# A change to a kernel

A Trainium2 kernel in raw Bass. Each change is traced through the code before it is run; then its result is given, and at the end why.

## The inputs

From the reference program:

~~~python
kernel_name = 'mk_decoder_postln_d1_seqx_r8_446e17'
~~~

The reference program's inputs, by name, type and shape:

~~~text
x: float32 [4, 256, 512]
ctx_4096: float32 [4, 1601, 512]
L0_attn_Wq: float32 [512, 512]
L0_attn_bq: float32 [512]
L0_attn_Wk: float32 [512, 512]
L0_attn_bk: float32 [512]
L0_attn_Wv: float32 [512, 512]
L0_attn_bv: float32 [512]
L0_attn_Wo: float32 [512, 512]
L0_attn_bo: float32 [512]
L0_xattn_Wq: float32 [512, 4096]
L0_xattn_bq: float32 [4096]
L0_xattn_Wkv: float32 [512, 2048]
L0_xattn_bkv: float32 [2048]
L0_xattn_Wo: float32 [4096, 512]
L0_xattn_bo: float32 [512]
L0_ffn_base_W: float32 [512, 512]
L0_ffn_gate_W: float32 [28, 512]
L0_ffn_lora_A: float32 [28, 8, 512]
L0_ffn_lora_B: float32 [28, 512, 8]
~~~

## The kernel

This version passes the check below. Parts that the changes do not touch are left out, as marked.

~~~python
from contextlib import ExitStack
import numpy as np
import concourse.bass as bass
from concourse import mybir
F32 = mybir.dt.float32
F32R = mybir.dt.float32r
BF16 = mybir.dt.bfloat16
U32 = mybir.dt.uint32
ALU = mybir.AluOpType
ACT = mybir.ActivationFunctionType
AX = mybir.AxisListType
P = 128
B, S, D = 4, 256, 512
DC = D // P
TB = S // P
NH, DH = 32, 16
HB = P // DH
NM = NH // HB
XH, XKV, XD = 32, 8, 128
G = XH // XKV
NP = XKV // 2
LK = 1601
KT = (LK + P - 1) // P
LAST = LK - (KT - 1) * P
LKP = LK + 1
# ... lines 26 to 28 left out
GA = NE + ER
EPS = 1e-5
NEG = -1.0e30
XSCALE = 1.0 / float(np.sqrt(XD))
SSCALE = 1.0 / float(np.sqrt(DH))
# ... lines 34 to 93 stand in the diff
             ("q", NHD * p + 2, 0), ("q", NHD * p + 3, 0), ("k", 2 * p + 1, 0)]
            + [("q", NHD * p + n, 0) for n in range(4, NHD)] + [("o", NHD * p + n, 0) for n in range(NHD)]]
W_N = len(W_PIECES)
W_AT = {w: i for i, w in enumerate(W_PIECES)}
SA_RAW = ["c", "w", "c", "w", "c", "w", "c"]
SA_W = SA_RAW.count("w")
HEAD_W = 3
def raw_at(b, m, i):
    if b == 0:
        return m * len(SA_RAW) + i
    return NM * len(CTX_PIECES) * b + W_N + m * len(CTX_PIECES) + i
def raw_of_weight(k):
# ... lines 106 to 114 stand in the diff
    return 2 * (i % 4) + i // 4
def late_first(rows):
    return rows.rearrange("p (a n) -> p a n", a=2)[:, ::-1, :]
def at(turn, per_turn, n):
    return turn * per_turn + (per_turn + n)
def build(nc, x, x_t, ctx_t, ws, wso, wk_in, wv_in, wq_in, wo_in, bo_s, bo_x, wb, wga, wlb, rope, consts, wk2, wv2, wq2, wo2, out, nb=B):
    with ExitStack() as ctx:
        def sb(name, shape, dt=F32, stack=ctx):
            return stack.enter_context(nc.sbuf_tensor(name, shape, dt))
        def sem(name):
            return ctx.enter_context(nc.semaphore(name))
        cst = sb("cst", [P, C_N])
# ... lines 127 to 142 left out
        ident = cst[:, C_ID:C_ID + P]
# ... lines 144 to 182 left out
        kh = sb("kh", [P, LKP], F32R)
        kl = sb("kl", [P, LKP], F32R)
        qh = sb("qh", [P, G, S], F32R)
# ... lines 186 to 192 stand in the diff
        oh = sb("oh", [P, 4, S], F32R)
# ... lines 194 to 210 stand in the diff
        raw_free, split_hi = sem("raw_free"), sem("split_hi")
        bias_ok, f_res = (sem(n) for n in ("bias_ok", "f_res"))
        ln, ln_sd, xt_ps, xt_ok, xl_ok = (sem(n) for n in ("ln", "ln_sd", "xt_ps", "xt_ok", "xl_ok"))
        f_mm, f_base, f_v, f_e, f_t, f_tc, f_o = (sem(n) for n in ("f_mm", "f_base", "f_v", "f_e", "f_t", "f_tc", "f_o"))
        wqk_ld, wv_ld, wo1_ld, s_qk, s_sw, s_vp = (sem(n) for n in ("wqk_ld", "wv_ld", "wo1_ld", "s_qk", "s_sw", "s_vp"))
        s_qkb, s_rope, s_v, s_vz = (sem(n) for n in ("s_qkb", "s_rope", "s_v", "s_vz"))
        s_qm, s_sc, s_mx, s_exp, s_rs, s_pn = (sem(n) for n in ("s_qm", "s_sc", "s_mx", "s_exp", "s_rs", "s_pn"))
        s_tp, s_ptc, s_pv, s_ot, s_y, s_res = (sem(n) for n in ("s_tp", "s_ptc", "s_pv", "s_ot", "s_y", "s_res"))
# ... lines 219 to 234 stand in the diff
            return b * NHI + HIGH_AT[job_] + 1
        block = ctx.enter_context(nc.Block())
        @block.sync
        def _(sp):
            sp.dma_start(cst[:, :], consts).then_inc(c_ld, 16)
# ... lines 240 to 256 left out
            def load_weight(k):
                kind, i, c = W_PIECES[k]
                src = {"k": wk_in, "v": wv_in, "q": wq_in, "o": wo_in}[kind]
                load_raw(raw_of_weight(k), src[i, :, c * 512:(c + 1) * 512], 512)
# ... lines 261 to 271 left out
            def load_k(t, kv):
                if t < nb * NP:
                    kept(t // NP, "k", 2 * (t % NP) + kv, 0)
                    sp.dma_start(wk[:, :, :, :].bitcast(F32), wk2[2 * (t % NP) + kv].rearrange("p e (c n) -> p e c n", c=DC)).then_inc(wk_ld, 16)
            def load_v(t):
                if t < nb * NP:
                    kept(t // NP, "v", t % NP, 1)
                    sp.dma_start(wvx[:, :, :, :].bitcast(F32), wv2[t % NP].rearrange("p e (c n) -> p e c n", c=DC)).then_inc(wvx_ld, 16)
            def load_q(n):
                if n < nb * NHB:
                    kept(n // NHB, "q", n % NHB, 0)
                    sp.dma_start(wq[:, n % 2, :, :, :].bitcast(F32),
                                 wq2[n % NHB].rearrange("p e (c n) -> p e c n", c=DC)).then_inc(wq_ld[n % 2], 16)
            def load_o(k):
                if k < nb * NHB // 2:
                    i = k % (NHB // 2)
                    kept(k // (NHB // 2), "o", 2 * i + 1, 0)
                    sp.dma_start(wo[:, :, :, :].bitcast(F32), wo2[2 * i:2 * i + 2].rearrange("n p e d -> p n e d")).then_inc(wo_ld, 16)
# ... lines 290 to 292 left out
            for b in range(nb):
                for m in range(NM):
# ... lines 295 to 301 left out
                    for k in range(len(CTX_PIECES)):
                        load_context(b, m, k, raw_at(b, m, 2 * k if b == 0 else k))
                        if b == 0:
                            if k:
                                store_weight(m * SA_W + k - 1)
                            if k < SA_W:
                                load_weight(m * SA_W + k)
                if b == 0:
                    load_k(0, 0)
# ... lines 311 to 349 stand in the diff
                sp.wait_ge(job, (b + 1) * NJ)
                load_o((b + 1) * NHB // 2)
# ... lines 352 to 362 left out
        def _(pool):
# ... lines 364 to 381 left out
            def split_weight(k):
                r = raw_of_weight(k)
                pool.wait_ge(raw_ld[r % 2], 16 * (r // 2 + 1))
                if k:
                    pool.wait_ge(w_st, 32 * k)
# ... lines 387 to 398 stand in the diff
                pool.wait_ge(oh_ok, 2 * n + 1)
                nc.gpsimd.tensor_copy(oh[:, n % 4, :], o).then_inc(oh_ok, 1)
                pool.wait_ge(oh_ok, 2 * n + 2)
                nc.gpsimd.tensor_tensor(ol[:, n % 4, :], o, oh[:, n % 4, :], ALU.subtract).then_inc(ot_ok, 1)
            for b in range(nb):
# ... lines 404 to 406 left out
                for m in range(NM):
                    for k in range(len(CTX_PIECES)):
                        ctx_low_part(b, m, k, raw_at(b, m, 2 * k if b == 0 else k))
                        if b == 0 and k < SA_W:
                            split_weight(m * SA_W + k)
# ... lines 412 to 430 stand in the diff
                act.wait_ge(ln, at(b, 3 * N_LN, N_LN * k + 4))
                nc.scalar.activation(rstd[:, :], mv[:, :, 1], ACT.Sqrt, bias=cst[:, C_EPS:C_EPS + 1]).then_inc(ln_sd, 1)
# ... lines 433 to 439 left out
            for b in range(nb):
# ... lines 441 to 491 left out
                        act.wait_ge(raw_ld[r % 2], 16 * (r // 2 + 1))
                        high_part(ctxh[:, m, a:z], raw[:, r % 2, 0:z - a])
# ... lines 494 to 528 stand in the diff
                job_high("K", 0, 1)
# ... lines 530 to 555 stand in the diff
                nc.scalar.activation(e21[:, :], dv21[:, :], ACT.Exp).then_inc(f_e, 1)
                for tb in range(TB):
                    act.wait_ge(f_t, at(b, TB, tb + 1))
                    for k, n in enumerate((P, ER - P)):
                        nc.scalar.activation(hgt[0:n, tb, k, :], pv[0:n, tb, k * P:(k + 1) * P], ACT.Copy).then_inc(f_tc, 1)
                deviation(b, 2)
# ... lines 562 to 569 stand in the diff
                def done(n):
                    dve.wait_ge(ln, at(b, 3 * N_LN, N_LN * k + n))
                for tb in range(TB):
                    summed(tb)
                    nc.vector.bn_stats(stats[:, tb, :], xres[:, tb, :]).then_inc(ln, 1)
                done(2)
                for tb in range(TB):
                    nc.vector.bn_aggr(mv[:, tb, :], stats[:, tb, :]).then_inc(ln, 1)
                between()
                dve.wait_ge(ln_sd, at(b, 3, k + 1))
                nc.vector.reciprocal(rstd[:, :], rstd[:, :]).then_inc(ln, 1)
                done(5)
                for tb in range(TB):
                    nc.vector.tensor_scalar(xres[:, tb, :], xres[:, tb, :], mv[:, tb, 0:1], rstd[:, tb:tb + 1],
                                            ALU.subtract, ALU.mult).then_inc(ln, 1)
            for b in range(nb):
# ... lines 586 to 647 left out
                for tb in range(TB):
                    dve.wait_ge(s_y, at(b, 2, tb + 1))
# ... lines 650 to 661 stand in the diff
                    if kind == "K":
                        kv, j = divmod(i, len(KCH))
                        a, n = KCH[j]
                        nc.vector.scalar_tensor_tensor(kl[:, a:a + n], src[:, 0:n],
                                                       cst[:, 2 * p + C_BK + kv:2 * p + C_BK + kv + 1],
                                                       kh[:, a:a + n], ALU.add, ALU.subtract).then_inc(freed, 1)
                    elif kind == "Q":
                        h = p * NHD + i
                        nc.vector.scalar_tensor_tensor(ql[:, h % G, :], src[:, 0:S], cst[:, C_BQ + h:C_BQ + h + 1],
                                                       qh[:, h % G, :], ALU.add, ALU.subtract).then_inc(freed, 1)
                    else:
# ... lines 673 to 701 stand in the diff
                for tb in range(TB):
                    dve.wait_ge(xt_ok, at(b, 4, tb + 1))
                    nc.vector.tensor_tensor(xl[:, :, tb * P:(tb + 1) * P], mx[:, tb, :].rearrange("p (c n) -> p c n", c=DC),
# ... lines 705 to 739 stand in the diff
                    fv[0] += 1
                def last():
# ... lines 742 to 777 left out
                for tb in range(TB):
                    nc.vector.tensor_tensor(xres[:, tb, :], xres[:, tb, :], bank[tb][:, :], ALU.add).then_inc(f_res, 1)
                layernorm(b, 2, lambda tb: dve.wait_ge(f_res, at(b, TB, tb + 1)))
# ... lines 781 to 787 stand in the diff
            def mm(dst, lhs, rhs, first, final):
                return nc.tensor.matmul(dst, lhs, rhs, start=first, stop=final)
# ... lines 790 to 795 left out
            for b in range(nb):
# ... lines 797 to 869 left out
                pe.wait_ge(s_ot, at(b * NM + (NM - 1), 1, 1))
                pe.wait_ge(wo1_ld, at(b, 16, 16))
                for tb in range(TB):
                    for m in range(NM):
                        last = mm(mx[:, tb, :], ots[:, m, tb * P:(tb + 1) * P], wos[:, m, 0:D], m == 0, m == NM - 1)
# ... lines 875 to 896 stand in the diff
                        kv, j = divmod(i, len(KCH))
                        if j == 0:
                            pe.wait_ge(wk_ld, 16 * (2 * (b * NP + p) + kv + 1))
                        a, n = KCH[j]
                        for c in range(DC):
                            mm(dst[:, 0:n], wk[:, 0, c, :], ctxh[:, c, a:a + n], c == 0, False)
                            mm(dst[:, 0:n], wk[:, 0, c, :], ctxl[:, c, a:a + n], False, False)
                            last = mm(dst[:, 0:n], wk[:, 1, c, :], ctxh[:, c, a:a + n], False, c == DC - 1)
# ... lines 905 to 913 left out
                    elif kind == "V":
# ... lines 915 to 917 left out
                        for c in range(DC):
# ... lines 919 to 921 left out
                            last = mm(dst[0:n, 0:2 * P], ctxl[:, c, keys], wvx[:, 0, c, :], False, c == DC - 1)
                    else:
# ... lines 924 to 926 left out
                        pe.wait_ge(ot_ok, at(n + 1, 1, 1))
                        rows = slice(tb * P, (tb + 1) * P)
                        for e in range(2):
                            o = (n + e) % 4
                            mm(dst[:, :], oh[:, o, rows], wo[:, e, 0, :], e == 0, False)
# ... lines 932 to 995 stand in the diff
                pe.wait_ge(f_ld, at(b, 48, 48))
                pe.wait_ge(xt_ok, at(b, 4, 4))
                for tb in range(TB):
                    rows = slice(tb * P, (tb + 1) * P)
                    for c in range(DC):
                        last = mm(mx[:, tb, 0:GA], xt[:, c, rows], wgat[:, c, :], c == 0, c == DC - 1)
# ... lines 1002 to 1029 left out
def lay_out(i):
# ... lines 1031 to 1035 left out
        rows = slice(m * P, (m + 1) * P)
        for k, (w, bias) in enumerate(kinds):
# ... lines 1038 to 1059 left out
    consts = np.zeros((P, C_N), np.float32)
    consts[:, C_ID:C_ID + P] = np.eye(P)
    consts[:, C_SW:C_SW + P] = np.eye(P)[np.arange(P) ^ 1]
    consts[:, C_HM:C_HM + HB] = np.arange(P)[:, None] // DH == np.arange(HB)
# ... lines 1064 to 1069 stand in the diff
    again = lambda v: c(np.concatenate([v, v[:1]]))
    return dict(
# ... lines 1072 to 1078 left out
~~~

## The check

Each version is built for the chip and then run in the instruction-level simulator with its race detector on. The run must end, and the outputs must be finite and agree with the reference within bounds. A version can fail by a data race, a semaphore race, a deadlock, NaN or inf, wrong values, a read of memory that it has not written, or a refusal by the build. The simulator fills memory that was never written with NaN and refuses most reads of bytes that still belong to an earlier tile.

## Change 1, to the kernel above

~~~diff
--- before.py
+++ after.py
@@ -34,60 +34,55 @@
 KCH = [(0, 400), (400, 400), (800, 400), (1200, 402)]
 CTX_PIECES = [(0, 400), (400, 800), (800, 1200), (1200, LK)]
 CTX_N = DC * len(CTX_PIECES)
-RING = 3
-PH = 3
+RING = 2
+PH = 4
 NHD = 2 * G
 NHB = NP * NHD
 NSL = (KT + 1) // 2
-SP_AT = ((112, 0, 400), (512, 400, 400), (1136, 800, 400), (1536, 1200, 402))
-PAIR_AT = ((112, 0, 800), (1136, 800, 801))
-S_SLOT = {0: ((0, 0),), 1: ((0, 1),), 3: ((1, 0), (1, 1))}
-EXP_SLOT = {2: 0, 5: 1}
-FIRST_JOBS = [("K", 0, 0), ("K", 0, 1), ("K", 0, 2), ("K", 0, 3), ("Q", 0, 0)] + [("V", 0, i) for i in range(5)] \
-    + [("Q", 0, 1)] + [("V", 0, i) for i in range(5, KT)]
+KEYS = [[(i, LAST if i == KT - 1 else P) for i in (2 * s, 2 * s + 1) if i < KT] for s in range(NSL)]
+SCORE, SHIFT, EXP, LOW, VALUE = -13, -4, -3, -2, 0
+MAX_TURN, MAX_COL, MAX_ROW, SUM_COL, SUM_ROW, HEAD_SUM, HEAD_END = -6, -5, -4, 5, 6, 7, 8
+SLOTS = range(SCORE, NSL * NHB + HEAD_END)
+def slot_of(g, start):
+    h, s = divmod(g - start, NSL)
+    return [(h, s)] if 0 <= h < NHB else []
+def head_of(g, start):
+    h, s = divmod(g - start, NSL)
+    return [h] if s == 0 and 0 <= h < NHB else []
+FIRST_JOBS = [("K", 0, 0), ("K", 0, 1), ("K", 0, 2), ("K", 0, 3), ("Q", 0, 0)]
 LAST_JOBS = [("O", NP - 1, 6), ("O", NP - 1, 7)]
-def slot_jobs(h, s):
-    p, n = divmod(h, NHD)
-    jobs = []
-    if n == 0 and p:
-        jobs += [("V", p, i) for i in (2 * s, 2 * s + 1) if i < KT]
-    if s == 2 and h + 2 < NHB:
-        jobs.append(("Q",) + divmod(h + 2, NHD))
-    if n % G == 2 and s >= 3:
-        if n == 2:
-            jobs.append(("K", p, 4 + s - 3))
-        elif p + 1 < NP:
-            jobs.append(("K", p + 1, s - 3))
-    if n % 2 and h >= 3 and s in (4, 5):
-        q, m = divmod(h - 3, NHD)
-        jobs.append(("O", q, m + s - 4))
+O_SLOTS = [(3, 3, 5), (2, 5, 6), (2, 5, 6), (3, 1, 3)]
+def jobs_by_slot():
+    jobs = {g: [] for g in SLOTS}
+    for i in range(KT):
+        jobs[SCORE + i].append(("V", 0, i))
+    for p in range(1, NP):
+        for i in range(KT):
+            jobs[NSL * (NHD * p - 1) + 1 + i * 10 // 12].append(("V", p, i))
+    for c in range(1, XKV):
+        for j, (head, s) in enumerate(((-3, 4), (-3, 5), (-3, 6), (-2, 1))):
+            jobs[NSL * (G * c + head) + s].append(("K", c // 2, c % 2 * len(KCH) + j))
+    for h in range(1, NHB):
+        jobs[NSL * h + SCORE - 6].append(("Q",) + divmod(h, NHD))
+    for k in range(NHB // 2 - 1):
+        after, *slots = O_SLOTS[k % 4]
+        for tb, s in enumerate(slots):
+            jobs[NSL * (2 * k + after) + s].append(("O", k // 4, 2 * (k % 4) + tb))
     return jobs
-def ring_uses():
-    at_ring = {("job",) + j: i for i, j in enumerate(FIRST_JOBS)}
-    for h in range(NHB):
-        for s in range(NSL):
-            at_ring["turn", h, s] = len(at_ring)
-            if s == 1 and h:
-                at_ring["rden", h - 1] = len(at_ring)
-            for j in slot_jobs(h, s):
-                at_ring[("job",) + j] = len(at_ring)
-    at_ring["rden", NHB - 1] = len(at_ring)
-    for j in LAST_JOBS:
-        at_ring[("job",) + j] = len(at_ring)
-    return at_ring
-RING_AT = ring_uses()
-NRING = len(RING_AT)
-JOB_AT = {use[1:]: i for i, use in enumerate(u for u in RING_AT if u[0] == "job")}
+JOBS = jobs_by_slot()
+JOB_AT = {j: i for i, j in enumerate(FIRST_JOBS + [j for g in SLOTS for j in JOBS[g]] + LAST_JOBS)}
 NJ = len(JOB_AT)
 HIGH_AT = {j: i for i, j in enumerate(j for j in JOB_AT if j[0] != "O")}
 NHI = len(HIGH_AT)
 assert NJ == NP * (2 * len(KCH) + KT + 2 * NHD)
-FIRST_SCORES = {("Q", 0, 0): 0, ("V", 0, 4): 1}
-FIRST_EXP = {("V", 0, 1): 0, ("V", 0, 6): 1}
-def slot_keys(s):
-    return [(i, LAST if i == KT - 1 else P) for i in (2 * s, 2 * s + 1) if i < KT]
-C_ID, C_HM, C_IOTA, C_EPS, C_BK, C_BV, C_BQ, C_SW, C_EO = 0, 128, 136, 164, 165, 173, 181, 213, 341
-C_N = C_EO + 2
+def chunk_of(s):
+    return min(min(LK, 2 * P * (s + 1)) - 1, LK - 2) // KCH[0][1]
+def last_slot_of(j):
+    a, n = KCH[j]
+    return min(a + n - 1, LK - 1) // (2 * P)
+PIECE_SLOTS = (0, 2, 4)
+C_ID, C_HM, C_IOTA, C_EPS, C_BK, C_BV, C_BQ, C_SW, C_EO, C_TAIL, C_ONE = 0, 128, 136, 164, 165, 173, 181, 213, 341, 343, 344
+C_N = C_ONE + 1
 W_QK = 2 * D + 2
 W_PIECES = [w for p in range(NP) for w in
             [("k", 2 * p, 0), ("q", NHD * p, 0), ("q", NHD * p + 1, 0), ("v", p, 0), ("v", p, 1),
@@ -106,9 +101,6 @@
     if k < NM * SA_W:
         return raw_at(0, k // SA_W, 2 * (k % SA_W) + 1)
     return NM * len(SA_RAW) + k - NM * SA_W
-def head_pieces(h):
-    first = NM * SA_W + HEAD_W * h
-    return range(min(first, W_N), min(first + HEAD_W, W_N))
 NSH = NM * HB
 QUAD_AT = {0: 0, 3: 1}
 def head(i):
@@ -186,7 +178,7 @@
         ql = sb("ql", [P, G, S], F32R)
         vh = sb("vh", [P, KT, 2 * P], F32R)
         vl = sb("vl", [P, KT, 2 * P], F32R)
-        pbuf = sb("pbuf", [P, 2, TB, LKP])
+        kept_s = sb("kept_s", [P, 2, KT, S])
         ph = sb("ph", [P, PH, 512], F32R)
         pl = sb("pl", [P, PH, 512], F32R)
         orw = sb("orw", [P, 2, S])
@@ -194,17 +186,17 @@
         ol = sb("ol", [P, 4, S], F32R)
         xh = sb("xh", [P, DC, S], F32R)
         xl = sb("xl", [P, DC, S], F32R)
-        mneg = sb("mneg", [P, 2, TB, 2])
-        mb = sb("mb", [P, 2, TB])
-        sums = sb("sums", [P, 2, TB, 2])
-        ssum = sb("ssum", [P, 2, TB])
-        rs = sb("rs", [P, 2, TB])
-        bank = [ctx.enter_context(nc.psum_tensor(f"bank{i}", [P, 512], F32)) for i in range(RING)]
+        mrow = sb("mrow", [P, 2, S])
+        mxa = sb("mxa", [P, 2 * S])
+        sua = sb("sua", [P, 2 * S])
+        mcol = sb("mcol", [P, TB])
+        rs = sb("rs", [P, TB])
+        bank = [ctx.enter_context(nc.psum_tensor(f"bank{i}", [P, 512], F32)) for i in range(3)]
         sp4 = ctx.enter_context(nc.psum_tensor("sp4", [P, 4, 512], F32))
         dn = ctx.enter_context(nc.psum_tensor("dn", [P, 512], F32))
-        spf = sp4[:, :, :].rearrange("p a n -> p (a n)")
         mx, pv = sp4[:, 0:2, :], sp4[:, 2:4, :]
         pj, s_bank, s_turn = bank[0], [bank[1][:, :], bank[2][:, :], mx[:, 0, :], mx[:, 1, :], pv[:, 0, :]], pv[:, 1, :]
+        sbank, pbank, mbank = [bank[2][:, :], sp4[:, 0, :]], [sp4[:, 1, :], sp4[:, 2, :]], sp4[:, 3, :]
         c_ld, c_set, phase, passed = (sem(n) for n in ("c_ld", "c_set", "phase", "passed"))
         x_ld, xt_ld, rp_ld, f_ld, stored = (sem(n) for n in ("x_ld", "xt_ld", "rp_ld", "f_ld", "stored"))
         raw_ld = [sem(f"raw_ld{n}") for n in range(2)]
@@ -219,16 +211,17 @@
         wk_ld, wvx_ld, wo_ld, w_hi, w_st = (sem(n) for n in ("wk_ld", "wvx_ld", "wo_ld", "w_hi", "w_st"))
         wq_ld = [sem(f"wq_ld{n}") for n in range(2)]
         job, job_hi, freed = sem("job"), sem("job_hi"), sem("freed")
-        sc_mm, mx_ok, mb_ok, exp_ok, rs_ok = (sem(n) for n in ("sc_mm", "mx_ok", "mb_ok", "exp_ok", "rs_ok"))
-        tr_mm, hi_ok, pv_mm, rd_mm, oc_ok, oh_ok, ot_ok = (sem(n) for n in ("tr_mm", "hi_ok", "pv_mm", "rd_mm", "oc_ok", "oh_ok", "ot_ok"))
+        sc_mm, cp_ok, mx_ok, tm_mm, mc_ok, mr_mm, mr_ok = (sem(n) for n in ("sc_mm", "cp_ok", "mx_ok", "tm_mm", "mc_ok", "mr_mm", "mr_ok"))
+        sb_ok, ph_ok, pr_ok, pl_ok, su_ok, sx_mm, rs_ok = (sem(n) for n in ("sb_ok", "ph_ok", "pr_ok", "pl_ok", "su_ok", "sx_mm", "rs_ok"))
+        pv_mm, rd_mm, oc_ok, nm_ok, oh_ok, ot_ok = (sem(n) for n in ("pv_mm", "rd_mm", "oc_ok", "nm_ok", "oh_ok", "ot_ok"))
         N_CONST = 2 * 16
         N_ROPE = 6
         N_LN = 7
         N_FV = 7 + 4 + 2 * TB + 1 + TB
-        def ring(b, *use):
-            return b * NRING + RING_AT[use]
-        def ring_bank(b, *use):
-            return bank[ring(b, *use) % RING]
+        def ring(b, *job_):
+            return b * NJ + JOB_AT[job_]
+        def ring_bank(b, *job_):
+            return bank[ring(b, *job_) % RING]
         def jobs_to(b, *job_):
             return b * NJ + JOB_AT[job_] + 1
         def high_to(b, *job_):
@@ -311,39 +304,38 @@
                     load_q(0)
                     load_q(1)
                     load_v(0)
-                sp.wait_ge(job, jobs_to(b, "K", 0, 3))
-                load_k(b * NP, 1)
-                for n in range(2):
-                    sp.wait_ge(job, jobs_to(b, "Q", 0, n))
-                    load_q(b * NHB + n + 2)
-                for h in range(NHB):
-                    p, n = divmod(h, NHD)
-                    if b == 0:
-                        pieces = head_pieces(h)
-                        for k in pieces:
-                            if k == pieces[0]:
-                                load_weight(k)
-                            if k < pieces[-1]:
-                                load_weight(k + 1)
+                def used(j):
+                    kind, p, i = j
+                    if kind == "K" and i % len(KCH) == len(KCH) - 1:
+                        c = 2 * p + i // len(KCH) + 1
+                        sp.wait_ge(job, jobs_to(b, *j))
+                        load_k(b * NP + c // 2, c % 2)
+                    elif kind == "Q":
+                        sp.wait_ge(job, jobs_to(b, *j))
+                        load_q(b * NHB + p * NHD + i + 2)
+                    elif kind == "O" and i % 2:
+                        sp.wait_ge(job, jobs_to(b, *j))
+                        load_o((b * NHB + p * NHD + i + 1) // 2)
+                for j in FIRST_JOBS:
+                    used(j)
+                for g in SLOTS:
+                    h, s = divmod(g, NSL)
+                    if b == 0 and 0 <= h < NHB and s in PIECE_SLOTS:
+                        k = NM * SA_W + HEAD_W * h + PIECE_SLOTS.index(s)
+                        if k == NM * SA_W:
+                            load_weight(k)
+                        if k + 1 < W_N:
+                            load_weight(k + 1)
+                        if k < W_N:
                             store_weight(k)
-                        if h == 2:
-                            load_o(0)
-                    if h + 2 < NHB:
-                        sp.wait_ge(job, jobs_to(b, "Q", *divmod(h + 2, NHD)))
-                        load_q(b * NHB + h + 4)
-                    if n == 4:
-                        sp.wait_ge(job, jobs_to(b, "V", p, KT - 1))
-                        load_v(b * NP + p + 1)
-                    if n == 2:
-                        sp.wait_ge(job, jobs_to(b, "K", p, 7))
-                        load_k(b * NP + p + 1, 0)
-                    if n == 6 and p + 1 < NP:
-                        sp.wait_ge(job, jobs_to(b, "K", p + 1, 3))
-                        load_k(b * NP + p + 1, 1)
-                    if n % 2 and h >= 3:
-                        sp.wait_ge(job, jobs_to(b, "O", (h - 3) // NHD, (h - 3) % NHD + 1))
-                        load_o((b * NHB + h - 3) // 2 + 1)
-                sp.wait_ge(sc_mm, at((b + 1) * NHB - 1, 4, 4))
+                    if b == 0 and (h, s) == (2, 0):
+                        load_o(0)
+                    if 0 <= h < NHB and h % NHD == 4 and s == 6:
+                        sp.wait_ge(job, jobs_to(b, "V", h // NHD, KT - 1))
+                        load_v(b * NP + h // NHD + 1)
+                    for j in JOBS[g]:
+                        used(j)
+                sp.wait_ge(sc_mm, (b + 1) * NHB * NSL)
                 sp.dma_start(wgat[:, :, :], wga).then_inc(f_ld, 16)
                 sp.dma_start(wbt[:, :, :], wb).then_inc(f_ld, 16)
                 sp.dma_start(wlbt[:, :, :], wlb).then_inc(f_ld, 16)
@@ -387,12 +379,19 @@
                 nc.gpsimd.tensor_copy(hib[:, :], raw[:, r % 2, :]).then_inc(w_hi, 1)
                 pool.wait_ge(w_hi, k + 1)
                 nc.gpsimd.tensor_tensor(lob[:, :], raw[:, r % 2, :], hib[:, :], ALU.subtract).then_inc(raw_free, 1)
+            def shift_scores(b, h, s):
+                n = b * NHB + h
+                i, z = 2 * s, 2 * s + len(KEYS[s])
+                pool.wait_ge(mr_ok, n + 1)
+                pool.wait_ge(cp_ok, n * NSL + s + 1)
+                nc.gpsimd.tensor_tensor(kept_s[:, n % 2, i:z, :], kept_s[:, n % 2, i:z, :],
+                                        mrow[:, n % 2, :].unsqueeze(1).broadcast_to([P, z - i, S]), ALU.subtract).then_inc(sb_ok, 1)
             def finish_head(b, h):
                 n = b * NHB + h
                 p, kv = h // NHD, h % NHD // G
                 bias = cst[:, 2 * p + C_BV + kv:2 * p + C_BV + kv + 1]
                 o = orw[:, n % 2, :]
-                pool.wait_ge(freed, ring(b, "rden", h) + RING + 1)
+                pool.wait_ge(nm_ok, n + 1)
                 if n >= 4:
                     pool.wait_ge(job, jobs_to((n - 4) // NHB, "O", *divmod((n - 4) % NHB | 1, NHD)))
                 nc.gpsimd.tensor_scalar(o, o, bias, None, ALU.add).then_inc(oh_ok, 1)
@@ -412,19 +411,23 @@
                 pool.wait_ge(xt_ps, at(b, 2 * TB, TB))
                 for tb in range(TB):
                     nc.gpsimd.tensor_tensor(xres[:, tb, :], xres[:, tb, :], box[:, :], ALU.add).then_inc(bias_ok, 1)
-                for h in range(NHB):
-                    if b == 0:
-                        for k in head_pieces(h):
+                for g in SLOTS:
+                    for h, s in slot_of(g, SHIFT):
+                        shift_scores(b, h, s)
+                    for h in head_of(g, HEAD_END):
+                        finish_head(b, h)
+                    h, s = divmod(g, NSL)
+                    if b == 0 and 0 <= h < NHB and s in PIECE_SLOTS:
+                        k = NM * SA_W + HEAD_W * h + PIECE_SLOTS.index(s)
+                        if k < W_N:
                             split_weight(k)
-                    if h:
-                        finish_head(b, h - 1)
                 finish_head(b, NHB - 1)
                 pool.wait_ge(job, (b + 1) * NJ)
                 nc.gpsimd.memset(vx[:, :, :, :], 0.0).then_inc(s_vz, 1)
         @block.scalar
         def _(act):
             for s_, n in ((ln_sd, 3), (xt_ok, 4), (f_e, 1), (f_tc, 4), (s_exp, 2 * HB), (s_ptc, HB), (s_ot, 1), (s_qkb, 2), (s_v, 2),
-                          (exp_ok, 4), (hi_ok, NSL), (oc_ok, 1)):
+                          ):
                 act.sem_inc(s_, n)
             act.wait_ge(c_ld, N_CONST)
             def deviation(b, k):
@@ -494,35 +497,57 @@
                 take_heads(NM - 1)
                 def job_high(kind, p, i):
                     act.wait_ge(job, jobs_to(b, kind, p, i))
-                    src = ring_bank(b, "job", kind, p, i)
+                    src = ring_bank(b, kind, p, i)
                     done = (job_hi, 1)
                     if kind == "K":
                         kv, j = divmod(i, len(KCH))
                         a, n = KCH[j]
-                        act.wait_ge(sc_mm, at(b * NHB + p * NHD + kv * G - 1, 4, 4))
+                        if b or p or kv:
+                            act.wait_ge(sc_mm, (b * NHB + p * NHD + kv * G - 1) * NSL + last_slot_of(j) + 1)
                         nc.scalar.activation(kh[:, a:a + n], src[:, 0:n], ACT.Identity,
                                              bias=cst[:, 2 * p + C_BK + kv:2 * p + C_BK + kv + 1]).then_inc(*done)
                     elif kind == "Q":
                         h = p * NHD + i
                         if b * NHB + h >= G:
-                            act.wait_ge(sc_mm, at(b * NHB + h - G, 4, 4))
+                            act.wait_ge(sc_mm, (b * NHB + h - G + 1) * NSL)
                         nc.scalar.activation(qh[:, h % G, :], src[:, 0:S], ACT.Identity,
                                              bias=cst[:, C_BQ + h:C_BQ + h + 1]).then_inc(*done)
                     elif kind == "V":
                         n = LAST if i == KT - 1 else P
-                        act.wait_ge(pv_mm, at(b * NHB + p * NHD - 1, NSL, i // 2 + 1))
+                        if b or p:
+                            act.wait_ge(pv_mm, (b * NHB + p * NHD - 1) * NSL + i // 2 + 1)
                         nc.scalar.activation(vh[0:n, i, :], src[0:n, 0:2 * P], ACT.Copy).then_inc(*done)
-                def exponentials(h, tb):
-                    n = b * NHB + h
-                    act.wait_ge(mb_ok, at(n, TB, tb + 1))
-                    for pair, (col, key, w) in enumerate(PAIR_AT):
-                        nc.scalar.activation(pbuf[:, n % 2, tb, key:key + w], spf[:, col:col + w], ACT.Exp,
-                                             bias=mb[:, n % 2, tb:tb + 1], scale=XSCALE,
-                                             accum_out=sums[:, n % 2, tb, pair:pair + 1]).then_inc(exp_ok, 1)
+                def keep_scores(h, s):
+                    n = b * NHB + h
+                    k = n * NSL + s
+                    src, dst = sbank[k % 2], kept_s[:, n % 2, 2 * s:2 * s + len(KEYS[s]), :].rearrange("p t q -> p (t q)")
+                    act.wait_ge(sc_mm, k + 1)
+                    if s == NSL - 1:
+                        nc.scalar.activation(dst, src[:, 0:S], ACT.Identity, bias=cst[:, C_TAIL:C_TAIL + 1]).then_inc(cp_ok, 1)
+                    else:
+                        nc.scalar.activation(dst, src[:, :], ACT.Copy).then_inc(cp_ok, 1)
+                def keep_max(h):
+                    n = b * NHB + h
+                    act.wait_ge(mr_mm, n + 1)
+                    if n >= 2:
+                        act.wait_ge(sb_ok, (n - 1) * NSL)
+                    nc.scalar.activation(mrow[:, n % 2, :], mbank[:, 0:S], ACT.Copy).then_inc(mr_ok, 1)
+                def exponentials(h, s):
+                    n = b * NHB + h
+                    k, cols = n * NSL + s, S * len(KEYS[s])
+                    src = kept_s[:, n % 2, 2 * s:2 * s + len(KEYS[s]), :].rearrange("p t q -> p (t q)")
+                    act.wait_ge(sb_ok, k + 1)
+                    if k >= PH:
+                        act.wait_ge(pv_mm, k - PH + 1)
+                    nc.scalar.activation(ph[:, k % PH, 0:cols], src, ACT.Exp, scale=XSCALE).then_inc(ph_ok, 1)
+                    if k >= 2:
+                        act.wait_ge(su_ok, k - 1)
+                    nc.scalar.activation(pbank[k % 2][:, 0:cols], src, ACT.Exp, scale=XSCALE).then_inc(pr_ok, 1)
                 def take_heads_sum(h):
                     n = b * NHB + h
-                    act.wait_ge(pv_mm, at(n, NSL, NSL))
-                    act.wait_ge(ot_ok, at(n, 1, -1))
+                    act.wait_ge(pv_mm, (n + 1) * NSL)
+                    if n >= 2:
+                        act.wait_ge(ot_ok, n)
                     nc.scalar.activation(orw[:, n % 2, :], dn[:, 0:S], ACT.Copy).then_inc(oc_ok, 1)
                 job_high("K", 0, 0)
                 deviation(b, 0)
@@ -530,26 +555,19 @@
                 job_high("K", 0, 2)
                 copy_xt(b, 0, xh)
                 job_high("K", 0, 3)
-                for j in FIRST_JOBS[4:]:
-                    job_high(*j)
-                    if j in FIRST_EXP:
-                        exponentials(0, FIRST_EXP[j])
-                for h in range(NHB):
-                    for s in range(NSL):
-                        k = (b * NHB + h) * NSL + s
-                        rows, cols = slot_keys(s)[0][1], S * len(slot_keys(s))
-                        act.wait_ge(tr_mm, at(k, 1, 1) + NSL - 1)
-                        act.wait_ge(pv_mm, at(k, 1, 1 - PH) + NSL - 1)
-                        nc.scalar.activation(ph[0:rows, k % PH, 0:cols], ring_bank(b, "turn", h, s)[0:rows, 0:cols],
-                                             ACT.Copy).then_inc(hi_ok, 1)
-                        if s == 1 and h:
-                            take_heads_sum(h - 1)
-                        if h + 1 < NHB and s in EXP_SLOT:
-                            exponentials(h + 1, EXP_SLOT[s])
-                        for j in slot_jobs(h, s):
-                            if j[0] != "O":
-                                job_high(*j)
-                take_heads_sum(NHB - 1)
+                job_high("Q", 0, 0)
+                for g in SLOTS:
+                    for h in head_of(g, HEAD_SUM):
+                        take_heads_sum(h)
+                    for h, s in slot_of(g, SCORE):
+                        keep_scores(h, s)
+                    for h in head_of(g, MAX_ROW):
+                        keep_max(h)
+                    for h, s in slot_of(g, EXP):
+                        exponentials(h, s)
+                    for j in JOBS[g]:
+                        if j[0] != "O":
+                            job_high(*j)
                 deviation(b, 1)
                 copy_xt(b, 1, xt)
                 act.wait_ge(f_v, at(b, N_FV, 7))
@@ -562,8 +580,7 @@
         @block.vector
         def _(dve):
             for s_, n in ((ln, 3 * N_LN), (f_res, TB), (f_v, N_FV), (s_rope, N_ROPE), (s_qm, 2), (s_mx, 2 * HB), (s_rs, HB),
-                          (s_pn, 2 * HB), (s_res, 2), (xl_ok, 2), (freed, RING), (mx_ok, 4), (mb_ok, TB),
-                          (rs_ok, 2)):
+                          (s_pn, 2 * HB), (s_res, 2), (xl_ok, 2), (freed, RING)):
                 dve.sem_inc(s_, n)
             dve.wait_ge(c_ld, N_CONST)
             def layernorm(b, k, summed, between=lambda: None):
@@ -650,12 +667,12 @@
                     dve.wait_ge(s_res, at(b, 2, tb - 1))
                     nc.vector.tensor_tensor(xres[:, tb, :], xres[:, tb, :], mx[:, tb, :], ALU.add).then_inc(s_res, 1)
                 def job_low(kind, p, i):
-                    src = ring_bank(b, "job", kind, p, i)
+                    src = ring_bank(b, kind, p, i)
                     if kind == "O":
                         tb = i % 2
                         dve.wait_ge(job, jobs_to(b, kind, p, i))
                         if p or i >= 2:
-                            dve.wait_ge(freed, ring(b, "job", kind, *divmod(p * NHD + i - 2, NHD)) + RING + 1)
+                            dve.wait_ge(freed, ring(b, kind, *divmod(p * NHD + i - 2, NHD)) + RING + 1)
                         nc.vector.tensor_tensor(xres[:, tb, :], xres[:, tb, :], src[:, :], ALU.add).then_inc(freed, 1)
                         return
                     dve.wait_ge(job_hi, high_to(b, kind, p, i))
@@ -673,29 +690,51 @@
                         n = LAST if i == KT - 1 else P
                         nc.vector.tensor_tensor(vl[0:n, i, :], src[0:n, 0:2 * P], vh[0:n, i, :],
                                                 ALU.subtract).then_inc(freed, 1)
-                def reduce_pair(h, tb, pair):
-                    n = b * NHB + h
-                    dve.wait_ge(sc_mm, at(n, 4, 2 * tb + pair + 1))
-                    col, _, w = PAIR_AT[pair]
-                    nc.vector.tensor_reduce(mneg[:, n % 2, tb, pair:pair + 1], spf[:, col:col + w], AX.X, ALU.max,
-                                            negate=True).then_inc(mx_ok, 1)
-                def exponent_bias(h, tb):
-                    n = b * NHB + h
-                    dve.wait_ge(mx_ok, at(n, 4, 2 * tb + 2))
-                    nc.vector.tensor_scalar(mb[:, n % 2, tb:tb + 1], mneg[:, n % 2, tb, 0:1], mneg[:, n % 2, tb, 1:2], XSCALE,
-                                            ALU.min, ALU.mult).then_inc(mb_ok, 1)
+                def maximum(h, s):
+                    n = b * NHB + h
+                    k, cols = n * NSL + s, S * len(KEYS[s])
+                    dve.wait_ge(cp_ok, k + 1)
+                    if s == 1:
+                        dve.wait_ge(tm_mm, n)
+                        last = kept_s[:, n % 2, 0:2, :].rearrange("p t q -> p (t q)")
+                    else:
+                        dve.wait_ge(mx_ok, n * (NSL - 1) + s - 1)
+                        last = mxa[:, 0:cols]
+                    if s == NSL - 1:
+                        nc.vector.tensor_tensor(mxa[0:LAST, 0:cols], sbank[k % 2][0:LAST, 0:cols], mxa[0:LAST, 0:cols],
+                                                ALU.max).then_inc(mx_ok, 1)
+                    else:
+                        nc.vector.tensor_tensor(mxa[:, 0:cols], sbank[k % 2][:, 0:cols], last, ALU.max).then_inc(mx_ok, 1)
+                def row_maxima(h):
+                    n = b * NHB + h
+                    dve.wait_ge(tm_mm, n + 1)
+                    dve.wait_ge(mr_mm, n)
+                    nc.vector.tensor_reduce(mcol[:, :], mbank.rearrange("p (a n) -> p a n", a=TB), AX.X, ALU.max).then_inc(mc_ok, 1)
+                def low_and_sum(h, s):
+                    n = b * NHB + h
+                    k, cols = n * NSL + s, S * len(KEYS[s])
+                    src = pbank[k % 2][:, 0:cols]
+                    dve.wait_ge(pr_ok, k + 1)
+                    dve.wait_ge(ph_ok, k + 1)
+                    if k >= PH:
+                        dve.wait_ge(pv_mm, k - PH + 1)
+                    nc.vector.tensor_tensor(pl[:, k % PH, 0:cols], src, ph[:, k % PH, 0:cols], ALU.subtract).then_inc(pl_ok, 1)
+                    if s == 0:
+                        dve.wait_ge(sx_mm, n)
+                        nc.vector.tensor_copy(sua[:, 0:cols], src).then_inc(su_ok, 1)
+                    else:
+                        dve.wait_ge(su_ok, k)
+                        nc.vector.tensor_tensor(sua[:, 0:cols], src, sua[:, 0:cols], ALU.add).then_inc(su_ok, 1)
                 def row_reciprocals(h):
                     n = b * NHB + h
-                    dve.wait_ge(exp_ok, at(n, 4, 4))
-                    nc.vector.tensor_reduce(ssum[:, n % 2, :], sums[:, n % 2, :, :], AX.X, ALU.add).then_inc(rs_ok, 1)
-                    dve.wait_ge(rs_ok, at(n, 2, 1))
-                    nc.vector.reciprocal(rs[:, n % 2, :], ssum[:, n % 2, :]).then_inc(rs_ok, 1)
+                    dve.wait_ge(sx_mm, n + 1)
+                    dve.wait_ge(rd_mm, n)
+                    nc.vector.reciprocal(rs[:, :], mbank[:, 0:TB]).then_inc(rs_ok, 1)
                 def normalize(h):
                     n = b * NHB + h
-                    dve.wait_ge(oc_ok, at(n, 1, 1))
-                    dve.wait_ge(rd_mm, at(n, 1, 1))
-                    nc.vector.tensor_tensor(orw[:, n % 2, :], ring_bank(b, "rden", h)[:, 0:S], orw[:, n % 2, :],
-                                            ALU.mult).then_inc(freed, 1)
+                    dve.wait_ge(oc_ok, n + 1)
+                    dve.wait_ge(rd_mm, n + 1)
+                    nc.vector.tensor_tensor(orw[:, n % 2, :], mbank[:, S:2 * S], orw[:, n % 2, :], ALU.mult).then_inc(nm_ok, 1)
                 layernorm(b, 0, lambda tb: dve.wait_ge(s_res, at(b, 2, tb + 1)), lambda: job_low("K", 0, 0))
                 job_low("K", 0, 1)
                 job_low("K", 0, 2)
@@ -705,35 +744,24 @@
                                             xh[:, :, tb * P:(tb + 1) * P], ALU.subtract).then_inc(xl_ok, 1)
                 job_low("K", 0, 3)
                 dve.wait_ge(bias_ok, at(b, 2 * TB, 2 * TB))
-                for j in FIRST_JOBS[4:]:
-                    job_low(*j)
-                    if j in FIRST_SCORES:
-                        tb = FIRST_SCORES[j]
-                        reduce_pair(0, tb, 0)
-                        reduce_pair(0, tb, 1)
-                        exponent_bias(0, tb)
-                for h in range(NHB):
-                    for s in range(NSL):
-                        k = (b * NHB + h) * NSL + s
-                        rows, cols = slot_keys(s)[0][1], S * len(slot_keys(s))
-                        dve.wait_ge(hi_ok, at(k, 1, 1) + NSL - 1)
-                        nc.vector.tensor_tensor(pl[0:rows, k % PH, 0:cols], ring_bank(b, "turn", h, s)[0:rows, 0:cols],
-                                                ph[0:rows, k % PH, 0:cols], ALU.subtract).then_inc(freed, 1)
-                        if s == 1 and h:
-                            normalize(h - 1)
-                        if h + 1 < NHB:
-                            for tb, pair in S_SLOT.get(s, ()):
-                                reduce_pair(h + 1, tb, pair)
-                                if pair == 1:
-                                    exponent_bias(h + 1, tb)
-                        for j in slot_jobs(h, s):
-                            job_low(*j)
-                        if s == 1:
-                            row_reciprocals(h)
-                normalize(NHB - 1)
+                job_low("Q", 0, 0)
+                for g in SLOTS:
+                    for j in JOBS.get(g - 1, ()):
+                        job_low(*j)
+                    for h, s in slot_of(g, LOW):
+                        low_and_sum(h, s)
+                    for h in head_of(g, MAX_COL):
+                        row_maxima(h)
+                    for h in head_of(g, SUM_COL):
+                        row_reciprocals(h)
+                    for h in head_of(g, HEAD_SUM):
+                        normalize(h)
+                    for h, s in slot_of(g, SCORE):
+                        if s:
+                            maximum(h, s)
                 for j in LAST_JOBS:
                     job_low(*j)
-                layernorm(b, 1, lambda tb: dve.wait_ge(freed, ring(b, "job", "O", NP - 1, NHD - 2 + tb) + RING + 1))
+                layernorm(b, 1, lambda tb: dve.wait_ge(freed, ring(b, "O", NP - 1, NHD - 2 + tb) + RING + 1))
                 fv = [0]
                 def step(ins):
                     ins.then_inc(f_v, 1)
@@ -781,7 +809,7 @@
         @block.tensor
         def _(pe):
             for s_, n in ((xt_ps, 4), (f_mm, TB), (f_base, 1), (f_t, TB), (f_o, TB), (s_qk, 2), (s_sw, 2), (s_vp, 1), (s_sc, HB), (s_tp, HB), (s_pv, HB),
-                          (s_y, 2), (sc_mm, 4), (tr_mm, NSL), (pv_mm, NSL), (rd_mm, 1)):
+                          (s_y, 2)):
                 pe.sem_inc(s_, n)
             pe.wait_ge(c_ld, N_CONST)
             pe.wait_ge(c_set, 6)
@@ -875,22 +903,50 @@
                     last.then_inc(s_y, 1)
                 pe.wait_ge(s_res, at(b, 2, 2))
                 pe.wait_ge(raw_free, raw_at(b, NM - 1, 3 if b else len(SA_RAW) - 1) + 1)
-                def scores(h, tb, pair):
+                def scores(h, s):
                     n = b * NHB + h
                     p = h // NHD
-                    pe.wait_ge(exp_ok, at(n, 4, 2 * tb + pair - 1))
-                    pe.wait_ge(freed, ring(b, "job", "Q", p, h % NHD) + RING + 1)
+                    k = n * NSL + s
+                    if k >= 2:
+                        a, z = divmod(k - 2, NSL)
+                        pe.wait_ge(cp_ok, k - 1)
+                        pe.wait_ge(mx_ok, a * (NSL - 1) + z)
+                    pe.wait_ge(freed, ring(b, "Q", p, h % NHD) + RING + 1)
                     if h % G == 0:
-                        pe.wait_ge(freed, ring(b, "job", "K", p, h % NHD // G * len(KCH) + 2 * pair + 1) + RING + 1)
-                    q = slice(tb * P, (tb + 1) * P)
-                    for col, key, w in SP_AT[2 * pair:2 * pair + 2]:
-                        dst = spf[:, col:col + w]
-                        mm(dst, qh[:, h % G, q], kh[:, key:key + w], True, False)
-                        mm(dst, ql[:, h % G, q], kh[:, key:key + w], False, False)
-                        last = mm(dst, qh[:, h % G, q], kl[:, key:key + w], False, True)
+                        pe.wait_ge(freed, ring(b, "K", p, h % NHD // G * len(KCH) + chunk_of(s)) + RING + 1)
+                    for e, (i, w) in enumerate(KEYS[s]):
+                        dst, keys = sbank[k % 2][0:w, e * S:(e + 1) * S], slice(i * P, i * P + w)
+                        mm(dst, kh[:, keys], qh[:, h % G, :], True, False)
+                        mm(dst, kh[:, keys], ql[:, h % G, :], False, False)
+                        last = mm(dst, kl[:, keys], qh[:, h % G, :], False, True)
                     last.then_inc(sc_mm, 1)
+                def turn_maxima(h):
+                    n = b * NHB + h
+                    pe.wait_ge(mx_ok, (n + 1) * (NSL - 1))
+                    if n >= 2:
+                        pe.wait_ge(nm_ok, n - 1)
+                    for tb in range(TB):
+                        for e in range(2):
+                            col = (2 * tb + e) * P
+                            last = nc.tensor.transpose(mbank[:, col:col + P], mxa[:, e * S + tb * P:e * S + (tb + 1) * P], ident)
+                    last.then_inc(tm_mm, 1)
+                def spread_maxima(h):
+                    n = b * NHB + h
+                    pe.wait_ge(mc_ok, n + 1)
+                    for tb in range(TB):
+                        last = nc.tensor.transpose(mbank[:, tb * P:(tb + 1) * P], mcol[:, tb:tb + 1].broadcast_to([P, P]), ident)
+                    last.then_inc(mr_mm, 1)
+                def sum_rows(h):
+                    n = b * NHB + h
+                    pe.wait_ge(su_ok, (n + 1) * NSL)
+                    pe.wait_ge(mr_ok, n + (2 if h + 1 < NHB else 1))
+                    for tb in range(TB):
+                        for e in range(2):
+                            last = mm(mbank[:, tb:tb + 1], sua[:, e * S + tb * P:e * S + (tb + 1) * P], cst[:, C_ONE:C_ONE + 1],
+                                      e == 0, e == 1)
+                    last.then_inc(sx_mm, 1)
                 def run_job(kind, p, i):
-                    r = ring(b, "job", kind, p, i)
+                    r = ring(b, kind, p, i)
                     dst = bank[r % RING]
                     pe.wait_ge(freed, r + 1)
                     if kind == "K":
@@ -932,64 +988,47 @@
                             mm(dst[:, :], ol[:, o, rows], wo[:, e, 0, :], False, False)
                             last = mm(dst[:, :], oh[:, o, rows], wo[:, e, 1, :], False, e == 1)
                     last.then_inc(job, 1)
-                def turn_weights(h, s):
-                    n, r = b * NHB + h, ring(b, "turn", h, s)
-                    pe.wait_ge(freed, r + 1)
-                    pe.wait_ge(exp_ok, at(n, 4, 3 if s < 3 else 4))
-                    for e, (i, w) in enumerate(slot_keys(s)):
-                        for tb in range(TB):
-                            col = e * S + tb * P
-                            last = nc.tensor.transpose(bank[r % RING][0:w, col:col + P],
-                                                       pbuf[:, n % 2, tb, i * P:i * P + w], ident)
-                    last.then_inc(tr_mm, 1)
                 def weigh(h, s):
                     n, kv = b * NHB + h, h % NHD // G
-                    k = (n * NSL + s) % PH
+                    k = n * NSL + s
                     if s == 0:
-                        pe.wait_ge(oc_ok, at(n, 1, 0))
-                    pe.wait_ge(freed, ring(b, "turn", h, s) + RING + 1)
+                        pe.wait_ge(oc_ok, n)
+                    pe.wait_ge(pl_ok, k + 1)
                     if h % NHD == 0:
-                        pe.wait_ge(freed, ring(b, "job", "V", h // NHD, slot_keys(s)[-1][0]) + RING + 1)
+                        pe.wait_ge(freed, ring(b, "V", h // NHD, KEYS[s][-1][0]) + RING + 1)
                     dst, w = dn[:, 0:S], slice(kv * P, (kv + 1) * P)
-                    for e, (i, r) in enumerate(slot_keys(s)):
+                    for e, (i, r) in enumerate(KEYS[s]):
                         cols = slice(e * S, (e + 1) * S)
-                        mm(dst, vh[0:r, i, w], ph[0:r, k, cols], i == 0, False)
-                        mm(dst, vh[0:r, i, w], pl[0:r, k, cols], False, False)
-                        last = mm(dst, vl[0:r, i, w], ph[0:r, k, cols], False, i == KT - 1)
+                        mm(dst, vh[0:r, i, w], ph[0:r, k % PH, cols], i == 0, False)
+                        mm(dst, vh[0:r, i, w], pl[0:r, k % PH, cols], False, False)
+                        last = mm(dst, vl[0:r, i, w], ph[0:r, k % PH, cols], False, i == KT - 1)
                     last.then_inc(pv_mm, 1)
                 def spread_reciprocals(h):
-                    n, r = b * NHB + h, ring(b, "rden", h)
-                    pe.wait_ge(freed, r + 1)
-                    pe.wait_ge(rs_ok, at(n, 2, 2))
+                    n = b * NHB + h
+                    pe.wait_ge(rs_ok, n + 1)
                     for tb in range(TB):
-                        last = nc.tensor.transpose(bank[r % RING][:, tb * P:(tb + 1) * P],
-                                                   rs[:, n % 2, tb:tb + 1].broadcast_to([P, P]), ident)
+                        last = nc.tensor.transpose(mbank[:, S + tb * P:S + (tb + 1) * P], rs[:, tb:tb + 1].broadcast_to([P, P]), ident)
                     last.then_inc(rd_mm, 1)
                 for j in FIRST_JOBS[0:3]:
                     run_job(*j)
                 transpose_x(b, 0)
                 for j in FIRST_JOBS[3:]:
                     run_job(*j)
-                    if j in FIRST_SCORES:
-                        for pair in range(2):
-                            scores(0, FIRST_SCORES[j], pair)
-                for h in range(NHB):
-                    for s in range(NSL):
-                        turn_weights(h, s)
-                        if s >= 2:
-                            weigh(h, s - 2)
-                        elif h:
-                            weigh(h - 1, NSL - 2 + s)
-                        if s == 1 and h:
-                            spread_reciprocals(h - 1)
-                        if h + 1 < NHB:
-                            for tb, pair in S_SLOT.get(s, ()):
-                                scores(h + 1, tb, pair)
-                        for j in slot_jobs(h, s):
-                            run_job(*j)
-                weigh(NHB - 1, NSL - 2)
-                weigh(NHB - 1, NSL - 1)
-                spread_reciprocals(NHB - 1)
+                for g in SLOTS:
+                    for h, s in slot_of(g, SCORE):
+                        scores(h, s)
+                    for h in head_of(g, MAX_ROW):
+                        spread_maxima(h)
+                    for h in head_of(g, SUM_ROW):
+                        spread_reciprocals(h)
+                    for j in JOBS[g]:
+                        run_job(*j)
+                    for h, s in slot_of(g, VALUE):
+                        weigh(h, s)
+                    for h in head_of(g, MAX_TURN):
+                        turn_maxima(h)
+                    for h in head_of(g, SUM_COL):
+                        sum_rows(h)
                 for j in LAST_JOBS:
                     run_job(*j)
                 transpose_x(b, 1)
@@ -1064,6 +1103,8 @@
     consts[:, C_EO:C_EO + 2] = np.arange(P)[:, None] // DH % 2 == np.arange(2)
     consts[:, C_IOTA:C_IOTA + NE] = np.arange(NE)
     consts[:, C_EPS] = EPS
+    consts[LAST:, C_TAIL] = NEG
+    consts[:, C_ONE] = 1.0
     consts[:, C_BK:C_BK + XKV] = i["L0_xattn_bkv"][:XKV * XD].reshape(XKV, XD).T
     consts[:, C_BV:C_BV + XKV] = i["L0_xattn_bkv"][XKV * XD:].reshape(XKV, XD).T
     consts[:, C_BQ:C_BQ + XH] = i["L0_xattn_bq"].reshape(XH, XD).T
~~~

### Trace

1. Hunks in order.
- Constants: RING 3→2, PH 3→4, new KEYS, SLOTS, JOBS, O_SLOTS, C_TAIL, C_ONE, and JOB_AT redefined; ring_uses and slot_jobs go.
- head_pieces goes, replaced by PIECE_SLOTS.
- Buffers: pbuf becomes kept_s; mrow, mxa, sua, mcol and rs are new or reshaped; PSUM views sbank (bank[2], sp4 0), pbank (sp4 1, 2), mbank (sp4 3).
- Semaphores: cp_ok, tm_mm, mc_ok, mr_mm, mr_ok, sb_ok, ph_ok, pr_ok, pl_ok, su_ok, sx_mm, nm_ok; ring() counts jobs only.
- SP: used(j) and weight streaming by slot.
- Pool: shift_scores; finish_head waits nm_ok; slot loop.
- ACT: pre-increments dropped; keep_scores, keep_max, exponentials.
- DVE: maximum, row_maxima, low_and_sum, reciprocals, normalize.
- PE: transposed scores, turn_maxima, spread_maxima, sum_rows, slot loop.
- Host: the constants for C_TAIL and C_ONE.

2. Numbers. KT=13, LAST=65, NSL=7, NHD=8, NHB=32. SLOTS is `range(SCORE, NSL * NHB + HEAD_END)`, so -13 to 231. PSUM is 3+4+1 = 8 banks. The SBUF growth is about 11 KiB per partition (ph and pl +4 KiB together, mrow, mxa and sua 6 KiB, kept_s about 1 KiB); the total cannot be formed because allocations are left out.

3. Does `sbank` get overwritten early? Turn k waits `cp_ok, k - 1` and `mx_ok, a * (NSL - 1) + z` for k-2. For k=2 that is cp_ok 1 and mx_ok 0: slot 0 has no DVE bank read, since `if s:` skips it. For k=9, (a,z)=(1,0), so mx_ok 6; for k=8, (0,6), also 6. The counts match six maxima per head.

4. The tail: slot 6 writes `sbank[k % 2][0:65, 0:256]`, while keep_scores reads all 128 partitions. At k=6 the bank is bank[2], filled on all partitions by turns 0, 2 and 4. The values are finite and `consts[LAST:, C_TAIL] = NEG` drives them to -1e30; their exponent is zero. The maximum uses `mxa[0:LAST...]`. Numerically sound.

5. Is `kept_s` overwritten while still wanted? Head n slot s is copied at g=7n-13+s, head n-2 is exponentiated at 7n-17+s. keep_scores waits sc_mm, whose PE turn waited on DVE maxima issued after the matching low_and_sum, which waited pr_ok. The in-place Pool shift waits mr_ok n+1, which follows every maximum of the head. Ordered by that chain.

6. `mbank`: turn_maxima writes 512 columns, row_maxima reads (tm_mm), spread_maxima overwrites 0:256 (mc_ok), keep_max reads (mr_mm). sum_rows of head n waits mr_ok n+2, so keep_max of head n+1 has finished. spread_reciprocals waits rs_ok, normalize waits rd_mm, and turn_maxima n+2 waits `nm_ok, n - 1` evaluated there as n+1. For n=1 no nm_ok wait exists, but mx_ok 12 follows keep_scores of head 1 slot 6, issued on ACT after keep_max(0). The start flags in sum_rows clear bits of the bank, yet the earlier column's group is already complete, so nothing is lost under the Trainium skill's PSUM page.

7. Could a slot deadlock? row_reciprocals on DVE at g=7h+5 waits for sum_rows, which PE issues after that slot's jobs; a third job in such a slot would need a release from DVE's next slot. Residue 5 holds K at heads 1 mod 4, O at heads 3, 4 and 6 mod 8, V at 7 mod 8, and Q sits at residue 2. At most one job appears there. Each earlier job is released at the head of DVE's slot by `JOBS.get(g - 1, ())`. The last is at g=215, well inside the range.

8. K replacement: chunk 0 for head 4c runs at g=28c-17 and waits for slot 1 of head 4c-1, issued at 28c-19. Chunk 3 runs at 28c-13 and needs slot 6, issued at 28c-14. First use of chunk 3 is slot 4 at 28c-9. V i=12 of p runs at offset 11 and its consumer at 13. These agree.

9. ot_ok: `act.wait_ge(ot_ok, n)` replaces at(n,1,-1), which is also n. The Pool pre-increment line is left out; the unchanged `pe.wait_ge(ot_ok, at(n + 1, 1, 1))` = n+3 for heads n, n+1 (n+2 finishes) implies one. Consistent.

10. Pool's slot loop end. The old loop called `finish_head(b, h - 1)` for h=1..31, then `finish_head(b, NHB - 1)` afterwards. The new loop has `for h in head_of(g, HEAD_END)`. For h=31, g=7·31+8=225. Is that inside SLOTS? The last g is 231, and head_of(225, 8) gives divmod(217,7)=(31,0), so [31]. Head 31 is finished inside the loop. The line `finish_head(b, NHB - 1)` still stands after the loop, so it is finished twice. ACT and DVE dropped their trailing calls; Pool did not.

11. The second call, b=0, n=31. `nm_ok, 32` already holds. `job` for (31-4)%32|1 = head 27's O job finished long before. It adds the bias to orw again, then waits oh_ok 63, already satisfied by 64 from the first call, and writes `oh[:, 3, :]`; then oh_ok 64, also stale, and writes `ol[:, 3, :]`. Those waits no longer hold anything back.

12. Who reads those bytes? LAST_JOBS ("O",3,6) and ("O",3,7) on PE, n=30, read `oh[:, o, rows]` and `ol[:, o, rows]` with o=(n+e)%4 = 2 and 3. Their wait, ot_ok 33, is met by the first finish (1 pre-increment + 32). The second pass's writes come after that increment, and `pool.wait_ge(job, (b + 1) * NJ)` stands only behind the second call. So nothing orders the Pool writes of oh/ol slot 3 against the PE reads. The stale oh_ok waits also leave Pool's own copy unsynchronised behind its bias add.

13. Aftermath: head 31's bias would be counted twice in whatever PE reads late, and oh_ok and ot_ok run ahead by two and one in the next batch, weakening further waits. Those come after the first collision.

14. Weighing. The slot pipeline, banks and job ring hold up. The repeated finish_head at the end of batch 0 is certain on every schedule and leaves Pool writing oh/ol while the final O jobs may read them. Wrong values would follow too, but the unordered accesses are met first. The forecast is a data race.

Verdict before the run: it fails with a data race (chance of passing: 4 in 100).

### Result

The version deadlocked.

~~~text
DeadlockException: Deadlock detected!
simulate(): machine quiescent with 5 timeline(s) still parked — deadlock:
  Core 0: SP waits for an instruction of its own.
  Core 0: SP is stuck at I-260 (DMACopy, kernel.py:268): w_st (Sem153) is 608 and must be >= 672. SP I-264 (DMACopy, kernel.py:259) would add 16, but comes 2 instructions after this wait, on the same engine; 121 more instructions would add to it.
  Core 0: ACT is stuck at I-6139 (EventSemaphore, just before kernel.py:542): sb_ok (Sem166) is 23 and must be >= 24. PL I-1583 (TensorTensor, kernel.py:387) would add 1, but comes 4 instructions after I-1577, where PL is stuck; 872 more instructions would add to it.
  Core 0: PL is stuck at I-1577 (EventSemaphore, just before kernel.py:379): raw_ld0 (Sem109) is 288 and must be >= 304. SP I-262 (DMACopy, kernel.py:246) would add 16, but comes 1 instruction after I-260, where SP is stuck; 53 more instructions would add to it.
  Core 0: PE is stuck at I-28840 (EventSemaphore, just before kernel.py:817): oc_ok (Sem175) is 2 and must be >= 3. ACT I-6145 (Activation, kernel.py:551) would add 1, but comes 4 instructions after I-6139, where ACT is stuck; 125 more instructions would add to it.
  Core 0: DVE is stuck at I-16140 (EventSemaphore, just before kernel.py:721): pr_ok (Sem168) is 23 and must be >= 24. ACT I-6142 (Activation, kernel.py:545) would add 1, but comes 2 instructions after I-6139, where ACT is stuck; 872 more instructions would add to it.
~~~

## Trying a fix

SP is parked in `load_k` on `w_st`, 608 against 672. 608 is 19 pieces, 0 to 18; 672 is 32 * 21, so piece 20, `("k", 2, 0)`, must be stored. `jobs_by_slot` puts the last K chunk of c=1 at g=15, head 2 slot 1, and the new `used(j)` loads the next K weights there. `PIECE_SLOTS` stores piece 18 at slot 0, but 19 and 20 only at slots 2 and 4, later on SP itself. The old code stored all three first. Pool's `raw_ld0`, then ACT, DVE and PE, starve behind SP. The K reload must follow the store at g=18; its weights are first needed at g=39, so a three-slot delay suffices. Counted alike, the other K, Q, V and O loads find their pieces stored. Step 10's repeated `finish_head` is still present and goes too.

~~~diff
--- before.py
+++ after.py
@@ -335,5 +335,9 @@
                         load_v(b * NP + h // NHD + 1)
                     for j in JOBS[g]:
-                        used(j)
+                        if j[0] != "K":
+                            used(j)
+                    for j in JOBS.get(g - 3, ()):
+                        if j[0] == "K":
+                            used(j)
                 sp.wait_ge(sc_mm, (b + 1) * NHB * NSL)
                 sp.dma_start(wgat[:, :, :], wga).then_inc(f_ld, 16)
@@ -422,5 +426,4 @@
                         if k < W_N:
                             split_weight(k)
-                finish_head(b, NHB - 1)
                 pool.wait_ge(job, (b + 1) * NJ)
                 nc.gpsimd.memset(vx[:, :, :, :], 0.0).then_inc(s_vz, 1)
~~~

At g=18 SP has issued the stores through piece 20 before it waits for 672. The K load for c+1 moves to 28c-10, ahead of its first job at 28c+11, and the last lands at g=186, inside `SLOTS`. Head 31 is finished once, at g=225, so `oh_ok` and `ot_ok` keep their counts. The remaining risk is a race or wrong values past head 3 or at a batch boundary, which the first run never reached; the printed waits look sound there. Chance of passing: 74 in 100.

The patched version passed the check.

The run confirms that with both hunks the kernel passes; neither hunk was tested alone, and the patched version was not run on a chip. The fault is cured. The delay holds back every K reload after `FIRST_JOBS`, in every batch, though by the printed counts it is needed just at c=1 of batch 0, so some early loading is given up. By the same counts, delaying that one reload would also do, but that was not run. The body of `kept` is left out: that it asks for 32 per stored piece is inferred from the 672 in the message and from the printed `pool.wait_ge(w_st, 32 * k)`.

## Why change 1 failed

The rule comes from the code and the message: an engine issues in program order, so a wait on SP cannot be met by a store that SP issues behind it. Before the change, head 2's whole piece loop stood ahead of `load_k` at n == 2, and that order protected the reload.

A chip would hang too (not run): the Trainium skill's hang guide names unsatisfiable semaphore waits.

The trace in hindsight. No step traced the SP hunk. Step 1 lists "SP: used(j) and weight streaming by slot", and nothing follows it up. Step 7 asks about deadlock just for the PE and DVE job ring, and step 8 dates the K jobs on PE and ACT, assuming without a check that their weights arrive. Setting `JOBS` beside `PIECE_SLOTS`, with `kept` called in `load_k`, would have shown the inversion.

Steps 10 to 12 read a real second fault: g = 225 finishes head 31 and the trailing `finish_head(b, NHB - 1)` repeats it. No run reached its race, since the deadlock comes around heads 2 and 3, and the patched version removes the trailing call. Step 14's "certain on every schedule" is false, since batch 0 never reaches that call, and so are its data-race forecast and its claim that the slot pipeline holds up.

Step 7 also misdates the last job of `JOBS`: k = 14 gives 7·30 + 6 = 216, not 215, harmlessly.

To carry over. When a change moves a load, or the stores it waits for, on a queue that issues both, list both by slot wherever the stores are issued (here in the first batch) and check that the awaited store comes earlier on that same queue.
